# Two transformer layers: softmax attention, FP4 FFN, linear attention, table-coded FFN

A Trainium2 kernel in raw Bass, and a series of changes to it. Each change is traced through the code, then its result is given.

The kernel runs two layers over 2 sequences of 512 tokens: causal rotary attention with 16 heads and an FFN with packed FP4 weights, then linear attention and an FFN whose weights are looked up in a 16-entry table. Each engine has its own instruction stream inside one block, and counted semaphores carry every order between them. Attention goes through 32 units (batch, head) in a software pipeline over `STEPS`: PE projects into PSUM, DVE multiplies by the rotary rows into `turned`, Pool combines these into `rr`, and ACT and Pool split `rr` into a high and a low float16 part. PE then forms each product from three terms, high by high, high by low and low by high. Buffers such as `stage`, `rr`, `rope` and `turned` are used again in later phases for unpacked weights, lookups and attention features.

## The inputs

The reference program's inputs, by name, type and shape:

~~~text
L0_attn_h: float32 [2, 512, 256]
L0_attn_wq: float32 [2048, 256]
L0_attn_bq: float32 [2048]
L0_attn_wk: float32 [2048, 256]
L0_attn_bk: float32 [2048]
L0_attn_wv: float32 [2048, 256]
L0_attn_bv: float32 [2048]
L0_attn_wo: float32 [256, 2048]
L0_attn_bo: float32 [256]
L0_attn_ln_g: float32 [256]
L0_attn_ln_b: float32 [256]
L0_ffn_gate_W_packed: int32 [2048, 128]
L0_ffn_gate_scales: float32 [2048, 8]
L0_ffn_up_W_packed: int32 [2048, 128]
L0_ffn_up_scales: float32 [2048, 8]
L0_ffn_down_W_packed: int32 [256, 1024]
L0_ffn_down_scales: float32 [256, 64]
L1_attn_W_qkv: float32 [768, 256]
L1_attn_W_out: float32 [256, 256]
L1_ffn_lut: float32 [16]
L1_ffn_gate_idx: int32 [688, 256]
L1_ffn_up_idx: int32 [688, 256]
L1_ffn_down_idx: int32 [256, 688]
~~~

## The kernel

This version passes the check below. Parts that the changes do not touch are left out, as marked.

~~~python
from contextlib import ExitStack
import concourse.bass as bass
from concourse import mybir
ALU = mybir.AluOpType
ACT = mybir.ActivationFunctionType
AX_X = mybir.AxisListType.X
F32 = mybir.dt.float32
F16 = mybir.dt.float16
BF16 = mybir.dt.bfloat16
FP8 = mybir.dt.float8e4
I32 = mybir.dt.int32
P = 128
B, S, D = 2, 512, 256
TPB = S // P
KC = D // P
HEADS, DK = 16, 128
HD = HEADS * DK
LN_EPS = 1e-5
MASKED = -1e30
X_SCALE = 16.0
W_SCALE = 256.0
P_SCALE = 64.0
UNITS = B * HEADS
TRI = TPB * (TPB + 1) // 2
W_COLS = 1024
W_PIECES = 4 * HD * KC // W_COLS + 2
W_ORDER = (tuple((w, c * HD) for w in range(3) for c in range(KC)) + ((3, 0), (3, W_COLS))
           + tuple((w, c * HD + W_COLS) for w in range(3) for c in range(KC)) + ((3, 2 * W_COLS), (3, 3 * W_COLS))
           + ((4, 0), (4, W_COLS)))
QK_W = 2 * KC
FIRST_W = 3 * KC
LOWS_AT = {0: (6,), 1: (7,), 2: (8,), 3: (9,), 4: (10,), 5: (11,), 6: (12,), 7: (13,), 8: (14,), 9: (15,), 11: (16,), 13: (17,)}
DVE_LOWS = (6, 8, 10, 12, 14, 16)
RESIDUAL_STEPS = {10: 0, 12: 1}
ALL_POOL_W = tuple(j for j in range(W_PIECES) if j not in DVE_LOWS)
MLP = 2048
M_TILES = MLP // P
NIBBLES = 2
Q_BLOCK = 32
Q_ROWS = Q_BLOCK // NIBBLES
Q_COLS = 512
Q_PIECES = 3 * MLP // Q_COLS
FP4_AS_FP8 = 64.0
DW = 1024
FT = D // P
ATT_SCALE = 16.0
CUM_EPS = 1e-9
OUT1_SCALE = (D // 16) ** -0.5
FFN_SCALE = 1 / W_SCALE
ATT1_SCALE = OUT1_SCALE / (ATT_SCALE * W_SCALE)
INTER = 688
I_TILES = -(-INTER // P)
LUT = 16
GU_COLS = KC * 2 * INTER
DOWN_COLS = I_TILES * D
HALF = P // 2
CHUNKS = tuple((c, min(512, GU_COLS - c)) for c in range(0, GU_COLS, 512)) + tuple(
    (GU_COLS + c, 512) for c in range(0, DOWN_COLS, 512))
LOOKUPS = 2 * len(CHUNKS)
LOOKUP_SLOTS = ((range(0, 4), 0), (range(9, 11), 8), (range(13, 16), 12))
SUMS = ((0, 0), (0, 1), (1, 0), (2, 0), (1, 1), (2, 1), (3, 0), (3, 1))
COPIED = ((0, 0), (0, 1), (2, 0), (3, 0))
NORMS = ((0, 0), (0, 1), (1, 0), (2, 0), (1, 1), (2, 1), (3, 0), (3, 1))
TURNS = ((0, 0), (0, 1), (1, 0), (1, 1), (2, 0), (3, 0), (2, 1), (3, 1))
def sandwich(nc, x_in, wqT, wkT, wvT, woT, bqT, bkT, bvT, bo, gT, bT, ropes, w1T, packed, scales, codes, lut, out):
    with ExitStack() as ctx:
        def sb(name, shape, dt):
            return ctx.enter_context(nc.sbuf_tensor(name, shape, dt))
        def sem(name):
            return ctx.enter_context(nc.semaphore(name))
        bank = [ctx.enter_context(nc.psum_tensor(f"bank{i}", [P, 512], F32)) for i in range(8)]
# ... lines 72 to 83 left out
        eps_out1 = sb("eps_out1", [P, 1], F32)
        unread = sb("unread", [P, 1], F32)
        xT = sb("xT", [P, 2, S], F32)
        stage = sb("stage", [P, 4, W_COLS], F32)
        xTh = sb("xTh", [P, KC, B * S], F16)
        xTl = sb("xTl", [P, KC, B * S], F16)
        identf = sb("identf", [P, P], F32)
        identb = sb("identb", [P, P], BF16)
        maskb = sb("maskb", [P, P], BF16)
        zerob = sb("zerob", [P, 512], BF16)
        wh = [sb(f"w{n}h", [P, 4096], F16) for n in "qkvo"]
        wl = [sb(f"w{n}l", [P, 4096], F16) for n in "qkvo"]
        bias_q = sb("bias_q", [P, HEADS], F32)
        bias_k = sb("bias_k", [P, HEADS], F32)
        bias_v = sb("bias_v", [P, HEADS], F32)
        bo_row = sb("bo_row", [P, D], F32)
        ln_g = sb("ln_g", [P, KC], F32)
        ln_b = sb("ln_b", [P, KC], F32)
        rope = sb("rope", [P, 4, S], F32)
        w1h = sb("w1h", [P, KC, DW], F16)
        w1l = sb("w1l", [P, KC, DW], F16)
        raw = stage[:, 0:2, :].rearrange("p i n -> p (i n)").bitcast(I32).rearrange("p (i n) -> p i n", n=Q_COLS)
        scl = stage[:, 2:4, :].rearrange("p i n -> p (i n)").rearrange("p (i n) -> p i n", n=Q_COLS)
        sign = xT[:, 0, :].bitcast(I32)
        lut_row = sb("lut_row", [P, LUT], F32)
        w2dh = sb("w2dh", [P, DOWN_COLS], F16)
        w2dl = sb("w2dl", [P, DOWN_COLS], F16)
        lut_own = sb("lut_own", [P, LUT // 2], F32)
        lut_h = sb("lut_h", [P, LUT // 2], F16)
        lut_l = sb("lut_l", [P, LUT // 2], F16)
        entry = sb("entry", [P, LUT // 2], F32)
        twice = sb("twice", [P, HALF], F32)
        spread = sb("spread", [P, LUT // 2, P], F16)
        turned = sb("turned", [P, 2, 4, S], F32)
        rr = sb("rr", [P, 2, S], F32)
        qkh = sb("qkh", [P, 2, 2, S], F16)
        qkl = sb("qkl", [P, 2, 2, S], F16)
        vh = sb("vh", [P, 2, S], F16)
        vl = sb("vl", [P, 2, S], F16)
        nmax = sb("nmax", [P, 2, TPB], F32)
        psum_row = sb("psum_row", [P, 2, TPB], F32)
        rinv = sb("rinv", [P, 2, TPB], F32)
        parts = sb("parts", [P, 2 * TRI * P], F16)
        pT = sb("pT", [P, 2, TPB, 2, S], F16)
        oh = sb("oh", [P, 2, S], F16)
        ol = sb("ol", [P, 2, S], F16)
        gel = turned[:, 0, 0:2, :]
        inter = turned[:, 0, 2:4, :]
        spare = turned[:, 1, :, :]
        prob = pT[:, :, :, :, :].rearrange("p w k i n -> p (w k i n)").bitcast(F32).rearrange(
            "p (w k n) -> p w k n", w=2, n=S)
        row_parts = [parts[:, q * (q + 1) * P:(q + 1) * (q + 2) * P].rearrange("p (k i n) -> p k i n", i=2, n=P)
                     for q in range(TPB)]
        ih = [qkh[:, i, 0, :] for i in range(2)]
        il = [qkl[:, i, 0, :] for i in range(2)]
        G_bank, U_bank = S_bank, T_bank
        side_bank = bank[6:8]
        w32 = [rr, rope[:, 0:2, :]]
        bits = [prob[:, 0, 2 * i:2 * i + 2, :].bitcast(I32) for i in range(NIBBLES)]
        idx = xa[:, :, :].rearrange("p t n -> p (t n)").bitcast(I32).rearrange("p (i n) -> p i n", n=512)
        idx16 = xT[:, 1, :].bitcast(F16).rearrange("p (i n) -> p i n", n=512)
        rope16 = spare[:, :, :].rearrange("p f s -> p (f s)").bitcast(F16).rearrange("p (e n) -> p e n", n=512)
        r16 = [a[:, :, :].rearrange("p w s -> p (w s)").bitcast(F16).rearrange("p (e n) -> p e n", n=512) for a in w32]
        hot = [[rope16[:, e, :] for e in range(LUT // 2)], [r16[e // 4][:, e % 4, :] for e in range(LUT // 2)]]
        neg, expo, pos, phi = ([a] * (B * FT - 1) + [z] for a, z in (
            (prob[:, 0, 0:2, :], spare[:, 0:2, :]), (prob[:, 0, 2:4, :], spare[:, 2:4, :]),
            (prob[:, 1, 0:2, :], rr), (prob[:, 1, 2:4, :], rope[:, 0:2, :])))
        kv, kv_sum, k_sum, num, den, att, ones = [stage[:, i // 2, i % 2 * 512:(i % 2 + 1) * 512] for i in range(7)]
        atth = [parts[:, i * S:(i + 1) * S] for i in range(FT)]
        attl = [parts[:, (FT + i) * S:(FT + i + 1) * S] for i in range(FT)]
        fh = [w[:, :].rearrange("p (c n) -> p c n", c=NIBBLES) for w in wh[0:3]]
        fl = [w[:, :].rearrange("p (c n) -> p c n", c=NIBBLES) for w in wl[0:3]]
        s_x = [sem("s_x0"), sem("s_x1")]
        s_small = sem("s_small")
        s_rope = sem("s_rope")
        s_bo = sem("s_bo")
        s_pT = [sem(f"s_pT{q}") for q in range(TPB)]
        g_wl = sem("g_wl")
        s_w = [sem(f"s_w{i}") for i in range(4)]
        s_out = sem("s_out")
        s_raw = [sem(f"s_raw{i}") for i in range(4)]
        s_idx = [sem(f"s_idx{i}") for i in range(4)]
        s_lut = sem("s_lut")
        d_bits = sem("d_bits")
        a_fh = sem("a_fh")
# ... lines 169 to 238 left out
        def w_piece(j):
            return W_ORDER[j]
        def w_high(j):
            w, c0 = w_piece(j)
            return wh[w][:, c0:c0 + W_COLS] if w < 4 else w1h[:, c0 // DW, :]
        def w_low(j):
            w, c0 = w_piece(j)
            return wl[w][:, c0:c0 + W_COLS] if w < 4 else w1l[:, c0 // DW, :]
        def lows_before(j):
            g = sum(i in ALL_POOL_W for i in range(j))
            return j - g, g
        def q_piece(j):
            c0 = j // 3 * Q_COLS
            return j % 3, slice(c0, c0 + Q_COLS)
        def lookup(s):
            c0, n = CHUNKS[s // 2]
            rows = slice(s % 2 * HALF, (s % 2 + 1) * HALF)
            if c0 < GU_COLS:
                return c0, n, rows, wh[3][rows, c0:c0 + n], wl[3][rows, c0:c0 + n]
            return c0, n, rows, w2dh[rows, c0 - GU_COLS:c0 - GU_COLS + n], w2dl[rows, c0 - GU_COLS:c0 - GU_COLS + n]
        def lookups_beside(m):
            for slots, first_lookup in LOOKUP_SLOTS:
                if m in slots:
                    s = first_lookup + 2 * (m - slots[0])
                    return s, s + 1
            return ()
        def unpack_beside(m):
            j = 3 * (m // 4 + 1) + m % 4
            return j if m % 4 < 3 and j < Q_PIECES else None
        def y_event(phase, b):
            k = NORMS.index((phase, b))
            return 2 * B + 2 * k - (b if phase == 3 else 0)
        def turn_bank(phase, b, c):
            return (proj_bank, S_bank[0])[c] if (phase, b) == (1, 0) else side_bank[c]
        def qkv_bank(n, w):
            return side_bank[(3 * (n % FT) + w) % 2]
        def i_rows(m):
            return min(P, INTER - m * P)
        block = ctx.enter_context(nc.Block())
        STEPS = range(-2, UNITS + 2)
        def there(u):
            return 0 <= u < UNITS
        def head(u):
            return u // HEADS, u % HEADS, u % 2
        @block.sync
        def _(sp):
# ... lines 285 to 288 left out
            def load_w(j):
                w, c0 = w_piece(j)
                if j >= 4:
                    by_dve, by_pool = lows_before(j - 3)
                    if j - 4 in ALL_POOL_W:
                        sp.wait_ge(g_wl, by_pool)
                    else:
                        sp.wait_ge(d_wl, by_dve)
# ... lines 297 to 306 left out
            def load_fp4(j):
                w, cols = q_piece(j)
                if j >= 4:
                    sp.wait_ge(g_w32, NIBBLES * (j - 3))
                sp.dma_start(raw[:, j % 4, :], packed[w, :, cols]).then_inc(s_raw[j % 4], 16)
                for g in range(P // Q_ROWS):
                    sp.dma_start(scl[g * Q_ROWS:(g + 1) * Q_ROWS, j % 4, :],
                                 scales[w, g, cols].partition_broadcast(Q_ROWS)).then_inc(s_raw[j % 4], 16)
# ... lines 315 to 323 left out
            for j in range(4):
                load_w(j)
            sp.dma_start(rope[:, :, :], ropes.rearrange("f p s -> p f s")).then_inc(s_rope, 16)
            sp.dma_start(bo_row[:, :], bo.partition_broadcast(P)).then_inc(s_bo, 16)
            for j in range(4, FIRST_W + 4):
                load_w(j)
            for s in STEPS:
# ... lines 331 to 335 left out
                if s == HEADS + 4:
                    sp.dma_start(lut_row[:, :], lut.partition_broadcast(P)).then_inc(s_lut, 16)
                    by_dve, by_pool = lows_before(W_PIECES)
                    sp.wait_ge(d_wl, by_dve)
                    sp.wait_ge(g_wl, by_pool)
                    for j in range(4):
                        load_fp4(j)
# ... lines 343 to 345 left out
            for s in range(LOOKUPS):
# ... lines 347 to 349 left out
                for h in range(2):
                    sp.dma_start(idx[h * HALF:(h + 1) * HALF, s % 4, 0:n], codes[rows, c0:c0 + n]).then_inc(s_idx[s % 4], 16)
            for b in range(B):
                sp.wait_ge(d_x, NORMS.index((3, b)) + 1)
# ... lines 354 to 356 left out
        def _(pool):
# ... lines 358 to 367 left out
                                   pattern=[[-1, P]], channel_multiplier=1).then_inc(g_ident, 1)
            pool.affine_select(out=maskb[:, :], in_=maskb[:, :], compare_op=ALU.is_ge, fill=MASKED, base=0,
                               pattern=[[-1, P]], channel_multiplier=1).then_inc(g_ident, 1)
            pool.wait_ge(g_ident, 3)
            pool.tensor_tensor(twice[:, :], identf[:, 0:HALF], identf[:, HALF:P], ALU.add).then_inc(g_twice, 1)
            def low_w(j):
                pool.wait_ge(a_wh, j + 1)
                pool.tensor_tensor(w_low(j), stage[:, j % 4, :], w_high(j), ALU.subtract).then_inc(g_wl, 1)
            def residual(b):
                pool.wait_ge(s_bo, 16)
                pool.wait_ge(d_nrm, b + 1)
                for t in range(b * TPB, (b + 1) * TPB):
                    last = pool.tensor_tensor(xa[:, t, :], xa[:, t, :], bo_row[:, :], ALU.add)
                last.then_inc(g_res, 1)
            for j in range(FIRST_W):
                low_w(j)
            def rotate(u):
                b, h, p = head(u)
                for w in range(2):
                    pool.wait_ge(d_rope, 2 * u + w + 1)
                    if u:
                        pool.wait_ge(g_qkl, 2 * u - 1 + w)
                    pool.tensor_tensor(rr[:, w, :], turned[:, p, 2 * w, :], turned[:, p, 2 * w + 1, :],
                                       ALU.add).then_inc(g_rot, 1)
            def low_qk(u):
                b, h, p = head(u)
                for w in range(2):
                    pool.wait_ge(a_qkh, 2 * u + w + 1)
                    pool.tensor_tensor(qkl[:, p, w, :], rr[:, w, :], qkh[:, p, w, :], ALU.subtract).then_inc(g_qkl, 1)
            def step(s):
                if there(s + 1):
                    rotate(s + 1)
                    low_qk(s + 1)
                for j in LOWS_AT.get(s, ()):
                    if j in ALL_POOL_W:
                        low_w(j)
                if s in RESIDUAL_STEPS:
                    residual(RESIDUAL_STEPS[s])
            def scaled(j):
                pool.wait_ge(d_bits, 2 * j + 2)
                if j >= 2:
                    pool.wait_ge(d_fl, NIBBLES * (j - 1))
                for c in range(NIBBLES):
                    code = bits[j % 2][:, c, :].bitcast(FP8).rearrange("p (n e) -> p n e", e=4)[:, :, 0]
                    pool.tensor_tensor(w32[j % 2][:, c, :], code, scl[:, j % 4, :], ALU.mult).then_inc(g_w32, 1)
            def low_inter(n, rows=P):
                pool.wait_ge(a_ih, n + 1)
                pool.tensor_tensor(il[n % 2][0:rows, :], inter[0:rows, n % 2, :], ih[n % 2][0:rows, :],
                                   ALU.subtract).then_inc(g_il, 1)
            def features(n):
                for w in range(2):
                    pool.wait_ge(a_expo, 2 * n + w + 1)
                    pool.tensor_tensor(phi[n][:, w, :], pos[n][:, w, :], expo[n][:, w, :], ALU.add).then_inc(g_phi, 1)
            def numerator(n):
                pool.wait_ge(d_cum, n + 1)
                pool.tensor_tensor(num, phi[n][:, 0, :], kv_sum, ALU.mult).then_inc(g_num, 1)
            def low_att(n):
                pool.wait_ge(a_atth, n + 1)
                pool.tensor_tensor(attl[n % FT], att, atth[n % FT], ALU.subtract).then_inc(g_attl, 1)
            for s in STEPS:
                step(s)
            pool.wait_ge(g_qkl, 2 * UNITS)
            for j in range(3):
                scaled(j)
# ... lines 432 to 463 left out
        def _(act):
            def std_of(event, eps=eps_ln):
                act.wait_ge(d_var, event + 1)
                act.activation(std[:, :], mv[:, :, 1], ACT.Sqrt, bias=eps[:, 0:1]).then_inc(a_std, 1)
            def std_y(phase, b):
                std_of(y_event(phase, b), eps_ln if (phase, b) in COPIED else eps_out1 if phase == 2 else eps_ffn)
            def std_x(phase, b):
                std_of(y_event(phase, b) + 1)
            act.wait_ge(g_const, 7)
            def high_xT0(b):
                for c in range(KC):
                    act.wait_ge(d_xT, b * KC + c + 1)
                    act.activation(xTh[:, c, b * S:(b + 1) * S], xT[:, c, :], ACT.Copy).then_inc(a_xTh, 1)
            def high_w(j):
                act.wait_ge(s_w[j % 4], 16 * (j // 4 + 1))
                last = act.activation(w_high(j), stage[:, j % 4, :], ACT.Copy, scale=W_SCALE)
                if j in ALL_POOL_W:
                    last = act.activation(stage[:, j % 4, :], stage[:, j % 4, :], ACT.Copy, scale=W_SCALE)
                last.then_inc(a_wh, 1)
            def table(func):
                act.activation(unread[:, :], eps_ln[:, :], func)
# ... lines 485 to 495 left out
            def exp(u, q):
                b, h, p = head(u)
                row = row_bank[q][:, 0:(q + 1) * P]
                act.wait_ge(d_max, TPB * u + q + 1)
                act.activation(row, row, ACT.Exp, bias=nmax[:, p, q:q + 1],
                               accum_out=psum_row[:, p, q:q + 1]).then_inc(a_exp, 1)
            def high_p(u, q):
                b, h, p = head(u)
                if q == 0:
                    act.wait_ge(d_rinv, 2 * u + 2)
                if u:
                    act.wait_ge(s_pT[q], 16 * u)
                act.activation(row_parts[q][:, :, 0, :], row_bank[q][:, 0:(q + 1) * P].rearrange("p (k n) -> p k n", n=P),
                               ACT.Copy, scale=rinv[:, p, q:q + 1]).then_inc(a_ph, 1)
            def high_qk(u, w):
                b, h, p = head(u)
                act.wait_ge(g_rot, 2 * u + w + 1)
                if u >= 2:
                    act.wait_ge(t_S, TPB * (u - 1))
                act.activation(qkh[:, p, w, :], rr[:, w, :], ACT.Copy).then_inc(a_qkh, 1)
            def high_v(u):
                b, h, p = head(u)
                act.wait_ge(t_v, u + 1)
                act.activation(vh[:, p, :], o_bank[:, :], ACT.Copy, scale=1 / (X_SCALE * W_SCALE)).then_inc(a_vh, 1)
            def high_o(u):
                b, h, p = head(u)
                act.wait_ge(t_pv, u + 1)
                if u >= 2:
                    act.wait_ge(t_op, u - 1)
                act.activation(oh[:, p, :], o_bank[:, :], ACT.Identity, bias=bias_v[:, h:h + 1]).then_inc(a_oh, 1)
            def step(s):
                if there(s - 2):
# ... lines 528 to 552 left out
            def high_fp4(j):
                w, cols = q_piece(j)
                for c in range(NIBBLES):
                    act.wait_ge(g_w32, NIBBLES * j + c + 1)
                    act.activation(fh[w][:, c, cols], w32[j % 2][:, c, :], ACT.Copy, scale=W_SCALE * FP4_AS_FP8).then_inc(a_fh, 1)
            def high_xT(phase, b):
                for c in range(KC):
                    act.wait_ge(t_xT, TURNS.index((phase, b)) * KC + c + 1)
                    act.activation(xTh[:, c, b * S:(b + 1) * S], turn_bank(phase, b, c)[:, :], ACT.Copy, scale=X_SCALE).then_inc(a_xTh, 1)
            def looked_up(s):
                c0, n, rows, w_h, w_l = lookup(s)
                act.wait_ge(t_lut, s + 1)
                act.activation(w_h, side_bank[1 - s % 2][0:HALF, 0:n], ACT.Copy)
                act.activation(w_l, side_bank[1 - s % 2][HALF:P, 0:n], ACT.Copy).then_inc(a_w2, 1)
# ... lines 567 to 577 left out
            def exponents(n):
                for w in range(2):
                    act.wait_ge(t_qkv, 3 * n + w + 1)
                    if n:
                        act.wait_ge(g_phi, 2 * (n - 1) + w + 1)
                    act.activation(pos[n][:, w, :], qkv_bank(n, w)[:, :], ACT.Relu, scale=1 / (X_SCALE * W_SCALE)).then_inc(a_pos, 1)
                for w in range(2):
                    act.wait_ge(d_neg, 2 * n + w + 1)
                    act.activation(expo[n][:, w, :], neg[n][:, w, :], ACT.Exp, scale=1 / (X_SCALE * W_SCALE)).then_inc(a_expo, 1)
            def high_att(n):
                act.wait_ge(d_att, n + 1)
                if n >= FT:
                    act.wait_ge(t_out1, n // FT)
                act.activation(atth[n % FT], att, ACT.Copy).then_inc(a_atth, 1)
# ... lines 592 to 600 left out
            def beside_first(m):
                if m == 0:
                    high_fp4(2)
                if m == 2:
                    std_y(0, 1)
                if m == 9:
                    std_x(0, 1)
            def beside_second(m):
                if m == 1:
                    std_x(1, 0)
                if m == 12:
                    std_y(2, 0)
                if m == 13:
                    std_x(2, 0)
# ... lines 615 to 626 left out
            def beside_fourth(m):
                if m == 1:
                    std_y(3, 0)
# ... lines 630 to 663 left out
        def _(dve):
            for e in range(LUT // 2):
                for h in range(2):
                    dve.memset(entry[h * HALF:(h + 1) * HALF, e:e + 1], float(2 * e + h)).then_inc(d_entry, 1)
            dve.wait_ge(d_entry, LUT)
            def spread_of(event, src):
                for t in range(TPB):
                    last = dve.bn_stats(stats[:, t, :], src[t])
                last.then_inc(d_bn, 1)
                dve.wait_ge(d_bn, event + 1)
                for t in range(TPB):
                    last = dve.bn_aggr(mv[:, t, :], stats[:, t, :])
                last.then_inc(d_var, 1)
            def rstd_of(event):
                dve.wait_ge(a_std, event + 1)
                dve.reciprocal(rstd[:, :], std[:, :]).then_inc(d_rstd, 1)
                dve.wait_ge(d_rstd, event + 1)
            def normalised(dst, src):
                for t in range(TPB):
                    last = dve.tensor_scalar(dst[t], src[t], mv[:, t, 0:1], rstd[:, t:t + 1], ALU.subtract, ALU.mult)
                return last
            def row_tiles(a, b):
                return [a[:, b * TPB + t, :] for t in range(TPB)]
            def first_norm(b):
                dve.wait_ge(s_x[b], 16)
                spread_of(2 * b, row_tiles(x, b))
                rstd_of(2 * b)
                normalised(row_tiles(xa, b), row_tiles(x, b)).then_inc(d_z, 1)
            def second_spread(b):
                dve.wait_ge(d_z, b + 1)
                spread_of(2 * b + 1, row_tiles(xa, b))
            def second_norm(b):
                rstd_of(2 * b + 1)
                normalised(row_tiles(nrm, b), row_tiles(xa, b)).then_inc(d_nrm, 1)
            def turned_x0(b):
                for c in range(KC):
                    n = b * KC + c
                    dve.wait_ge(t_xT, n + 1)
                    dve.tensor_scalar(xT[:, c, :], T_bank[c][:, :], ln_g[:, c:c + 1], ln_b[:, c:c + 1],
                                      ALU.mult, ALU.add).then_inc(d_xT, 1)
            def low_xT0(b):
                for c in range(KC):
                    dve.wait_ge(a_xTh, b * KC + c + 1)
                    dve.tensor_tensor(xTl[:, c, b * S:(b + 1) * S], xT[:, c, :], xTh[:, c, b * S:(b + 1) * S],
                                      ALU.subtract).then_inc(d_xTl, 1)
            def prepare(s):
                for j in LOWS_AT.get(s, ()):
                    if j in DVE_LOWS:
                        dve.wait_ge(a_wh, j + 1)
                        dve.scalar_tensor_tensor(out=w_low(j), in0=stage[:, j % 4, :], scalar=W_SCALE, in1=w_high(j),
                                                 op0=ALU.mult, op1=ALU.subtract).then_inc(d_wl, 1)
            first_norm(0)
            second_spread(0)
            second_norm(0)
            dve.wait_ge(s_small, 16 * 5)
            for v, scale in ((ln_g, X_SCALE), (ln_b, X_SCALE), (bias_v, P_SCALE), (bias_q, X_SCALE * W_SCALE),
                             (bias_k, X_SCALE * W_SCALE)):
                dve.tensor_scalar(v[:, :], v[:, :], scale, None, ALU.mult).then_inc(d_vec, 1)
            dve.wait_ge(d_vec, 5)
            turned_x0(0)
# ... lines 724 to 726 left out
            def unpacked(j):
                r, (low, high) = raw[:, j % 4, :], (bits[j % 2][:, c, :] for c in range(NIBBLES))
                dve.wait_ge(s_raw[j % 4], 16 * (1 + P // Q_ROWS) * (j // 4 + 1))
                if j >= 2:
                    dve.wait_ge(g_w32, NIBBLES * (j - 1))
                if j:
                    dve.wait_ge(d_bits, 2 * j)
                dve.tensor_scalar(low, r, 2, 0x1C, ALU.logical_shift_left, ALU.bitwise_and)
                dve.tensor_scalar(high, r, 2, 0x1C, ALU.logical_shift_right, ALU.bitwise_and)
                dve.tensor_scalar(sign, r, 4, 0x80, ALU.logical_shift_left, ALU.bitwise_and).then_inc(d_bits, 1)
            def signed(j):
                r, (low, high) = raw[:, j % 4, :], (bits[j % 2][:, c, :] for c in range(NIBBLES))
                dve.wait_ge(d_bits, 2 * j + 1)
                dve.tensor_tensor(low, low, sign, ALU.bitwise_or)
                dve.scalar_tensor_tensor(out=high, in0=r, scalar=0x80, in1=high,
                                         op0=ALU.bitwise_and, op1=ALU.bitwise_or).then_inc(d_bits, 1)
            def top(u, q):
                b, h, p = head(u)
                dve.wait_ge(t_S, TPB * u + q + 1)
                dve.tensor_reduce(nmax[:, p, q:q + 1], row_bank[q][:, 0:(q + 1) * P], AX_X, ALU.max,
                                  negate=True).then_inc(d_max, 1)
            def rotate(u, w):
                b, h, p = head(u)
                bias = (bias_q, bias_k)[w][:, h:h + 1]
                dve.wait_ge(t_proj, 2 * u + w + 1)
                if u >= 2:
                    dve.wait_ge(g_rot, 2 * (u - 1))
                dve.scalar_tensor_tensor(out=turned[:, p, 2 * w, :], in0=proj_bank[:, :], scalar=bias, in1=rope[:, 2 * w, :],
                                         op0=ALU.add, op1=ALU.mult)
                low, high = slice(0, HALF), slice(HALF, P)
                dve.scalar_tensor_tensor(out=turned[low, p, 2 * w + 1, :], in0=proj_bank[high, :], scalar=bias[high, :],
                                         in1=rope[high, 2 * w + 1, :], op0=ALU.add, op1=ALU.mult)
                dve.scalar_tensor_tensor(out=turned[high, p, 2 * w + 1, :], in0=proj_bank[low, :], scalar=bias[low, :],
                                         in1=rope[low, 2 * w + 1, :], op0=ALU.add, op1=ALU.mult).then_inc(d_rope, 1)
            def inverse(u):
                b, h, p = head(u)
                dve.wait_ge(a_exp, TPB * (u + 1))
                dve.reciprocal(rinv[:, p, :], psum_row[:, p, :]).then_inc(d_rinv, 1)
                dve.wait_ge(d_rinv, 2 * u + 1)
                dve.tensor_scalar(rinv[:, p, :], rinv[:, p, :], P_SCALE, None, ALU.mult).then_inc(d_rinv, 1)
            def low_p(u, q):
                b, h, p = head(u)
                dve.wait_ge(a_ph, TPB * u + q + 1)
                dve.scalar_tensor_tensor(out=row_parts[q][:, :, 1, :],
                                         in0=row_bank[q][:, 0:(q + 1) * P].rearrange("p (k n) -> p k n", n=P),
                                         scalar=rinv[:, p, q:q + 1], in1=row_parts[q][:, :, 0, :],
                                         op0=ALU.mult, op1=ALU.subtract).then_inc(d_pl, 1)
            def low_v(u):
                b, h, p = head(u)
                dve.wait_ge(a_vh, u + 1)
                dve.scalar_tensor_tensor(out=vl[:, p, :], in0=o_bank[:, :], scalar=1 / (X_SCALE * W_SCALE), in1=vh[:, p, :],
                                         op0=ALU.mult, op1=ALU.subtract).then_inc(d_vl, 1)
            def low_o(u):
                b, h, p = head(u)
                dve.wait_ge(a_oh, u + 1)
                dve.scalar_tensor_tensor(out=ol[:, p, :], in0=o_bank[:, :], scalar=bias_v[:, h:h + 1], in1=oh[:, p, :],
                                         op0=ALU.add, op1=ALU.subtract).then_inc(d_ol, 1)
            def step(s):
                if there(s):
# ... lines 786 to 820 left out
            def row_tile(banks, t):
                return banks[t // 2][:, t % 2 * D:t % 2 * D + D]
            def block_out(phase, b):
                if (phase, b) not in COPIED:
                    return [row_tile(side_bank if phase == 2 else acc_bank, t) for t in range(TPB)]
                src = nrm if (phase, b) == (3, 0) else y
                return [src[:, t, :] for t in range(TPB)]
            def take_sums(phase, b, banks, scale):
                for t, dst in enumerate(block_out(phase, b)):
                    if phase:
# ... lines 831 to 835 left out
                dve.wait_ge(d_acc, SUMS.index((phase, b)) + 1)
            def add(phase, b):
                k = NORMS.index((phase, b))
                rstd_of(y_event(phase, b))
# ... lines 840 to 846 left out
                rows = x[:, b * TPB:(b + 1) * TPB, :]
                dve.tensor_tensor(rows, rows, y[:, :, :], ALU.add).then_inc(d_x, 1)
            def spread_of_x(phase, b):
                dve.wait_ge(d_x, NORMS.index((phase, b)) + 1)
                spread_of(y_event(phase, b) + 1, row_tiles(x, b))
            def norm(phase, b):
                rstd_of(y_event(phase, b) + 1)
                normalised(row_tiles(nrm, b), row_tiles(x, b)).then_inc(d_nrm, 1)
            def attention_sums(b):
                dve.wait_ge(t_op, HEADS * (b + 1))
                dve.wait_ge(g_res, b + 1)
                take_sums(0, b, acc_bank, 1 / (P_SCALE * W_SCALE))
            def low_fp4(j):
                w, cols = q_piece(j)
                for c in range(NIBBLES):
                    dve.wait_ge(a_fh, NIBBLES * j + c + 1)
                    dve.scalar_tensor_tensor(out=fl[w][:, c, cols], in0=w32[j % 2][:, c, :], scalar=W_SCALE * FP4_AS_FP8,
                                             in1=fh[w][:, c, cols], op0=ALU.mult, op1=ALU.subtract).then_inc(d_fl, 1)
            def low_xT(phase, b):
                for c in range(KC):
                    dve.wait_ge(a_xTh, TURNS.index((phase, b)) * KC + c + 1)
                    dve.scalar_tensor_tensor(out=xTl[:, c, b * S:(b + 1) * S], in0=turn_bank(phase, b, c)[:, :], scalar=X_SCALE,
                                             in1=xTh[:, c, b * S:(b + 1) * S],
                                             op0=ALU.mult, op1=ALU.subtract).then_inc(d_xTl, 1)
            def lut_spread():
                dve.wait_ge(s_lut, 16)
# ... lines 873 to 879 left out
                dve.wait_ge(d_lut, 2)
                dve.tensor_tensor(lut_l[:, :], lut_own[:, :], lut_h[:, :], ALU.subtract).then_inc(d_lut, 1)
                dve.wait_ge(d_lut, 3)
                for e in range(LUT // 2):
# ... lines 884 to 898 left out
            def product_of(n, rows=P):
# ... lines 900 to 903 left out
                dve.scalar_tensor_tensor(out=inter[0:rows, n % 2, :], in0=U_bank[n % 2][0:rows, :],
                                         scalar=1 / (X_SCALE * W_SCALE), in1=gel[0:rows, n % 2, :],
                                         op0=ALU.mult, op1=ALU.mult).then_inc(d_inter, 1)
            def negatives(n):
                for w in range(2):
                    dve.wait_ge(a_pos, 2 * n + w + 1)
                    dve.tensor_scalar(neg[n][:, w, :], qkv_bank(n, w)[:, :], 0.0, None, ALU.min).then_inc(d_neg, 1)
            def denominator(n):
                dve.wait_ge(g_phi, 2 * n + 2)
                dve.tensor_tensor_scan(k_sum, ones, phi[n][:, 1, :], 0.0, ALU.mult, ALU.add).then_inc(d_den, 1)
                dve.wait_ge(d_den, 4 * n + 1)
                if n:
                    dve.wait_ge(d_att, n)
                dve.tensor_tensor(den, phi[n][:, 0, :], k_sum, ALU.mult).then_inc(d_den, 1)
                dve.wait_ge(d_den, 4 * n + 2)
                dve.tensor_scalar(den, den, CUM_EPS, None, ALU.add).then_inc(d_den, 1)
                dve.wait_ge(d_den, 4 * n + 3)
                dve.reciprocal(den, den).then_inc(d_den, 1)
            def weighted(n):
                dve.wait_ge(t_qkv, 3 * n + 3)
                dve.wait_ge(g_phi, 2 * n + 2)
                dve.scalar_tensor_tensor(out=kv, in0=qkv_bank(n, 2)[:, :], scalar=ATT_SCALE / (X_SCALE * W_SCALE),
                                         in1=phi[n][:, 1, :], op0=ALU.mult, op1=ALU.mult).then_inc(d_kv, 1)
                dve.wait_ge(d_kv, n + 1)
                if n:
                    dve.wait_ge(g_num, n)
                dve.tensor_tensor_scan(kv_sum, ones, kv, 0.0, ALU.mult, ALU.add).then_inc(d_cum, 1)
            def attend(n):
                dve.wait_ge(d_den, 4 * n + 4)
                dve.wait_ge(g_num, n + 1)
                if n:
                    dve.wait_ge(g_attl, n)
                dve.tensor_tensor(att, num, den, ALU.mult).then_inc(d_att, 1)
# ... lines 937 to 1051 left out
        def _(pe):
            def product(dst, lhs, rhs, start, stop, skip=False):
                terms = ((lhs[0], rhs[0]), (lhs[0], rhs[1]), (lhs[1], rhs[0]))
                for i, (l, r) in enumerate(terms):
                    last = pe.matmul(dst, l, r, start=start and i == 0, stop=stop and i == 2, skip_group_check=skip)
                return last
            pe.wait_ge(g_ident, 3)
            def turn_norm0(b):
                pe.wait_ge(d_nrm, b + 1)
                for c in range(KC):
                    for t in range(TPB):
                        last = pe.transpose(T_bank[c][:, t * P:(t + 1) * P], nrm[:, b * TPB + t, c * P:(c + 1) * P],
                                            identf[:, :])
                    last.then_inc(t_xT, 1)
            def keep_warm(n):
                with pe.Fori(0, n):
                    for _ in range(4):
                        pe.matmul(S_bank[1][:, :], identb[:, :], zerob[:, :], start=True, stop=True)
# ... lines 1070 to 1073 left out
            def lows_done(j):
                by_dve, by_pool = lows_before(j + 1)
                if j in ALL_POOL_W:
                    pe.wait_ge(g_wl, by_pool)
                else:
                    pe.wait_ge(d_wl, by_dve)
# ... lines 1080 to 1143 left out
            def step(s):
# ... lines 1145 to 1162 left out
                if s == UNITS:
                    pe.wait_ge(d_rope, 2 * UNITS)
                    pe.wait_ge(d_pl, TPB * UNITS)
                    turn_norm(1, 0, even_odd)
                if there(s - 1):
                    weigh(s - 1)
            def open_sums():
                for a in acc_bank:
                    pe.matmul(a[:, :], identb[:, :], zerob[:, :], start=True, stop=False, skip_group_check=True)
# ... lines 1172 to 1180 left out
            def x_parts(b, c):
                return [a[:, c, b * S:(b + 1) * S] for a in (xTh, xTl)]
            def even_odd(c):
                return slice(c, D, NIBBLES)
            def halves(c):
                return slice(c * P, (c + 1) * P)
            def look_up(s):
# ... lines 1188 to 1249 left out
            def row_tile(t):
                return acc_bank[t // 2][:, t % 2 * D:t % 2 * D + D]
            def fp4_weights(b):
                def weights(w, m, c):
                    if b == 0 and m % 4 == 0 and c == 0:
                        pe.wait_ge(d_fl, NIBBLES * (m // 4 * 3 + w + 1))
                    if w < 2:
                        return [f[w][:, c, m * P:(m + 1) * P] for f in (fh, fl)]
                    return [f[2][:, m % NIBBLES, m // NIBBLES * D:(m // NIBBLES + 1) * D] for f in (fh, fl)]
                return weights
            def table_weights(w, m, c):
                if w < 2:
                    o = (c * 2 + w) * INTER + m * P
                    return [a[:, o:o + i_rows(m)] for a in (wh[3], wl[3])]
                return [a[0:i_rows(m), m * D:(m + 1) * D] for a in (w2dh, w2dl)]
            def beside_first(k):
                if k == 26:
                    turn_norm(1, 1, even_odd)
# ... lines 1268 to 1281 left out
            def beside_third(k):
                if k == 4:
                    turn_norm(2, 1, halves)
                for i, slot in enumerate((5, 5, 7, 7, 7, 9)):
                    if k == slot:
                        project1(1, i)
# ... lines 1288 to 1298 left out
            pe.wait_ge(d_xTl, (TURNS.index((1, 1)) + 1) * KC)
            pe.wait_ge(g_wl, len(ALL_POOL_W))
            for m in range(M_TILES):
                gate_up(run2 + m, m, 1, fp4_weights(1), all_rows, beside_second)
# ... lines 1303 to 1313 left out
            out_project1(1)
            down(run4 - 1, I_TILES - 1, None, table_weights, i_rows)
            pe.wait_ge(d_acc, SUMS.index((2, 1)) + 1)
            turn_norm(3, 1, halves)
            pe.wait_ge(d_xTl, (TURNS.index((3, 1)) + 1) * KC)
            for m in range(I_TILES):
                gate_up(run4 + m, m, 1, table_weights, i_rows, lambda k: None)
                if m:
                    down(run4 + m - 1, m - 1, (3, 0), table_weights, i_rows)
            down(run4 + I_TILES - 1, I_TILES - 1, None, table_weights, i_rows)
def kernel(**inputs):
    import numpy as np
    import concourse.bacc as bacc
    from concourse.bass_utils import run_bass_kernel_spmd
    a = {k: np.asarray(v) for k, v in inputs.items()}
    f32 = np.float32
    theta = f32(1.0) / np.power(f32(10000.0), np.arange(0, DK, 2, dtype=f32) / f32(DK))
    angle = (np.arange(S, dtype=np.float32)[None, :] * np.concatenate([theta, theta])[:, None]).astype(np.float64)
    turned = np.where(np.arange(DK)[:, None] < DK // 2, 1.0, -1.0) * np.sin(angle)
    scale = np.array([1.0 / np.sqrt(DK)] * 2 + [1.0] * 2)[:, None, None] / (X_SCALE * W_SCALE)
    ropes = (np.stack([np.cos(angle), turned] * 2) * scale).astype(np.float32)
    def by_hidden(w):
        rows = w.shape[0]
        return w.reshape(rows, MLP // (NIBBLES * P), P, NIBBLES).transpose(0, 1, 3, 2).reshape(rows, MLP)
    def by_row(w, rows):
        return w.reshape(-1, rows, w.shape[1]).transpose(1, 0, 2).reshape(rows, -1)
    gate_up = np.concatenate([a["L1_ffn_gate_idx"].T, a["L1_ffn_up_idx"].T], axis=1)
    down = np.concatenate([a["L1_ffn_down_idx"].T, np.zeros((I_TILES * P - INTER, D), a["L1_ffn_down_idx"].dtype)])
    arrays = {
        "x": a["L0_attn_h"],
        "wqT": a["L0_attn_wq"].T, "wkT": a["L0_attn_wk"].T, "wvT": a["L0_attn_wv"].T, "woT": a["L0_attn_wo"].T,
        "bqT": a["L0_attn_bq"].reshape(HEADS, DK).T, "bkT": a["L0_attn_bk"].reshape(HEADS, DK).T,
        "bvT": a["L0_attn_bv"].reshape(HEADS, DK).T, "bo": a["L0_attn_bo"],
        "gT": a["L0_attn_ln_g"].reshape(KC, P).T, "bT": a["L0_attn_ln_b"].reshape(KC, P).T,
        "ropes": ropes,
        "w1T": np.concatenate([a["L1_attn_W_qkv"].T, a["L1_attn_W_out"].T], axis=1),
        "packed": np.stack([by_hidden(a["L0_ffn_gate_W_packed"].T), by_hidden(a["L0_ffn_up_W_packed"].T),
                            by_row(a["L0_ffn_down_W_packed"].T, P)]),
        "scales": np.stack([by_hidden(a["L0_ffn_gate_scales"].T), by_hidden(a["L0_ffn_up_scales"].T),
                            by_row(a["L0_ffn_down_scales"].T, P // Q_ROWS)]),
        "codes": np.concatenate([by_row(gate_up, P), by_row(down, P)], axis=1),
        "lut": a["L1_ffn_lut"],
    }
    arrays = {f"in_{k}": np.ascontiguousarray(v) for k, v in arrays.items()}
    nc = bacc.Bacc("TRN2", target_bir_lowering=False, num_devices=1)
    args = [nc.dram_tensor(k, v.shape, mybir.dt.from_np(v.dtype), kind="ExternalInput").ap() for k, v in arrays.items()]
    args.append(nc.dram_tensor("out", (B, S, D), F32, kind="ExternalOutput").ap())
    sandwich(nc, *args)
    return run_bass_kernel_spmd(nc, [arrays], core_ids=[0]).results[0]["out"]
~~~

## The check

Each version is built for the chip and then run in the instruction-level simulator with its race detector on. The run must end, and the outputs must be finite and agree with the reference within bounds. A version can fail by a data race (a PSUM bank conflict among them), a semaphore race, a deadlock, NaN or inf, wrong values, a read of memory that it has not written, or a refusal by the build. The simulator fills memory that was never written with NaN and refuses most reads of bytes that still belong to an earlier tile.

## Change 1, to the kernel above

~~~diff
--- before.py
+++ after.py
@@ -99,7 +99,7 @@
         bo_row = sb("bo_row", [P, D], F32)
         ln_g = sb("ln_g", [P, KC], F32)
         ln_b = sb("ln_b", [P, KC], F32)
-        rope = sb("rope", [P, 4, S], F32)
+        rope = sb("rope", [P, 2, S], F32)
         w1h = sb("w1h", [P, KC, DW], F16)
         w1l = sb("w1l", [P, KC, DW], F16)
         raw = stage[:, 0:2, :].rearrange("p i n -> p (i n)").bitcast(I32).rearrange("p (i n) -> p i n", n=Q_COLS)
@@ -138,16 +138,16 @@
         il = [qkl[:, i, 0, :] for i in range(2)]
         G_bank, U_bank = S_bank, T_bank
         side_bank = bank[6:8]
-        w32 = [rr, rope[:, 0:2, :]]
+        w32 = [rr, rope]
         bits = [prob[:, 0, 2 * i:2 * i + 2, :].bitcast(I32) for i in range(NIBBLES)]
         idx = xa[:, :, :].rearrange("p t n -> p (t n)").bitcast(I32).rearrange("p (i n) -> p i n", n=512)
         idx16 = xT[:, 1, :].bitcast(F16).rearrange("p (i n) -> p i n", n=512)
         rope16 = spare[:, :, :].rearrange("p f s -> p (f s)").bitcast(F16).rearrange("p (e n) -> p e n", n=512)
-        r16 = [a[:, :, :].rearrange("p w s -> p (w s)").bitcast(F16).rearrange("p (e n) -> p e n", n=512) for a in w32]
+        r16 = [a[:, :, :].rearrange("p w s -> p (w s)").bitcast(F16).rearrange("p (e n) -> p e n", n=512) for a in (rr, rope)]
         hot = [[rope16[:, e, :] for e in range(LUT // 2)], [r16[e // 4][:, e % 4, :] for e in range(LUT // 2)]]
         neg, expo, pos, phi = ([a] * (B * FT - 1) + [z] for a, z in (
             (prob[:, 0, 0:2, :], spare[:, 0:2, :]), (prob[:, 0, 2:4, :], spare[:, 2:4, :]),
-            (prob[:, 1, 0:2, :], rr), (prob[:, 1, 2:4, :], rope[:, 0:2, :])))
+            (prob[:, 1, 0:2, :], rr), (prob[:, 1, 2:4, :], rope)))
         kv, kv_sum, k_sum, num, den, att, ones = [stage[:, i // 2, i % 2 * 512:(i % 2 + 1) * 512] for i in range(7)]
         atth = [parts[:, i * S:(i + 1) * S] for i in range(FT)]
         attl = [parts[:, (FT + i) * S:(FT + i + 1) * S] for i in range(FT)]
@@ -383,14 +383,21 @@
                 low_w(j)
             def rotate(u):
                 b, h, p = head(u)
-                for w in range(2):
-                    pool.wait_ge(d_rope, 2 * u + w + 1)
-                    if u:
-                        pool.wait_ge(g_qkl, 2 * u - 1 + w)
-                    pool.tensor_tensor(rr[:, w, :], turned[:, p, 2 * w, :], turned[:, p, 2 * w + 1, :],
-                                       ALU.add).then_inc(g_rot, 1)
+                low, high = slice(0, HALF), slice(HALF, P)
+                cos_a, sin_a, cos_b, sin_b = (turned[:, p, i, :] for i in range(4))
+                pool.wait_ge(d_rope, 2 * u + 2)
+                if u:
+                    pool.wait_ge(g_qkl, 2 * u)
+                pieces = [j for k in range(u - 1) for j in LOWS_AT.get(k, ()) if j in ALL_POOL_W]
+                pool.wait_ge(g_wl, FIRST_W + len(pieces))
+                if u - 2 in RESIDUAL_STEPS:
+                    pool.wait_ge(g_res, RESIDUAL_STEPS[u - 2] + 1)
+                for w, part in enumerate((low, high)):
+                    pool.tensor_tensor(rr[low, w, :], cos_a[part], sin_b[part], ALU.subtract)
+                    pool.tensor_tensor(rr[high, w, :], cos_b[part], sin_a[part], ALU.add).then_inc(g_rot, 1)
             def low_qk(u):
                 b, h, p = head(u)
+                pool.wait_ge(g_rot, 2 * u + 2)
                 for w in range(2):
                     pool.wait_ge(a_qkh, 2 * u + w + 1)
                     pool.tensor_tensor(qkl[:, p, w, :], rr[:, w, :], qkh[:, p, w, :], ALU.subtract).then_inc(g_qkl, 1)
@@ -751,13 +758,10 @@
                 dve.wait_ge(t_proj, 2 * u + w + 1)
                 if u >= 2:
                     dve.wait_ge(g_rot, 2 * (u - 1))
-                dve.scalar_tensor_tensor(out=turned[:, p, 2 * w, :], in0=proj_bank[:, :], scalar=bias, in1=rope[:, 2 * w, :],
+                dve.scalar_tensor_tensor(out=turned[:, p, 2 * w, :], in0=proj_bank[:, :], scalar=bias, in1=rope[:, 0, :],
                                          op0=ALU.add, op1=ALU.mult)
-                low, high = slice(0, HALF), slice(HALF, P)
-                dve.scalar_tensor_tensor(out=turned[low, p, 2 * w + 1, :], in0=proj_bank[high, :], scalar=bias[high, :],
-                                         in1=rope[high, 2 * w + 1, :], op0=ALU.add, op1=ALU.mult)
-                dve.scalar_tensor_tensor(out=turned[high, p, 2 * w + 1, :], in0=proj_bank[low, :], scalar=bias[low, :],
-                                         in1=rope[low, 2 * w + 1, :], op0=ALU.add, op1=ALU.mult).then_inc(d_rope, 1)
+                dve.scalar_tensor_tensor(out=turned[:, p, 2 * w + 1, :], in0=proj_bank[:, :], scalar=bias, in1=rope[:, 1, :],
+                                         op0=ALU.add, op1=ALU.mult).then_inc(d_rope, 1)
             def inverse(u):
                 b, h, p = head(u)
                 dve.wait_ge(a_exp, TPB * (u + 1))
@@ -1329,9 +1333,13 @@
     f32 = np.float32
     theta = f32(1.0) / np.power(f32(10000.0), np.arange(0, DK, 2, dtype=f32) / f32(DK))
     angle = (np.arange(S, dtype=np.float32)[None, :] * np.concatenate([theta, theta])[:, None]).astype(np.float64)
-    turned = np.where(np.arange(DK)[:, None] < DK // 2, 1.0, -1.0) * np.sin(angle)
-    scale = np.array([1.0 / np.sqrt(DK)] * 2 + [1.0] * 2)[:, None, None] / (X_SCALE * W_SCALE)
-    ropes = (np.stack([np.cos(angle), turned] * 2) * scale).astype(np.float32)
+    scale = np.where(np.arange(DK)[:, None] < DK // 2, 1.0 / np.sqrt(DK), 1.0) / (X_SCALE * W_SCALE)
+    ropes = np.stack([np.cos(angle) * scale, np.sin(angle) * scale]).astype(np.float32)
+    def by_half(q, k):
+        halves = np.stack([a.reshape(HEADS, NIBBLES, DK // NIBBLES, -1) for a in (q, k)], axis=2)
+        return halves[:, 0].reshape(HD, -1), halves[:, 1].reshape(HD, -1)
+    w_first, w_second = by_half(a["L0_attn_wq"], a["L0_attn_wk"])
+    b_first, b_second = by_half(a["L0_attn_bq"], a["L0_attn_bk"])
     def by_hidden(w):
         rows = w.shape[0]
         return w.reshape(rows, MLP // (NIBBLES * P), P, NIBBLES).transpose(0, 1, 3, 2).reshape(rows, MLP)
@@ -1341,8 +1349,8 @@
     down = np.concatenate([a["L1_ffn_down_idx"].T, np.zeros((I_TILES * P - INTER, D), a["L1_ffn_down_idx"].dtype)])
     arrays = {
         "x": a["L0_attn_h"],
-        "wqT": a["L0_attn_wq"].T, "wkT": a["L0_attn_wk"].T, "wvT": a["L0_attn_wv"].T, "woT": a["L0_attn_wo"].T,
-        "bqT": a["L0_attn_bq"].reshape(HEADS, DK).T, "bkT": a["L0_attn_bk"].reshape(HEADS, DK).T,
+        "wqT": w_first.T, "wkT": w_second.T, "wvT": a["L0_attn_wv"].T, "woT": a["L0_attn_wo"].T,
+        "bqT": b_first.reshape(HEADS, DK).T, "bkT": b_second.reshape(HEADS, DK).T,
         "bvT": a["L0_attn_bv"].reshape(HEADS, DK).T, "bo": a["L0_attn_bo"],
         "gT": a["L0_attn_ln_g"].reshape(KC, P).T, "bT": a["L0_attn_ln_b"].reshape(KC, P).T,
         "ropes": ropes,
~~~

This change regroups the query and key projection weights and biases by rotary half, shrinks `rope` to two rows, and moves the cross-half combination from the Vector engine into Pool's `rotate`. Two things are to be checked: whether the `g_rot`, `g_qkl`, `g_wl` and `g_res` waits order every access to `turned` and `rr`, and whether `rr[:, w, :]` holds the rotated query or key under the new layout.

DVE's `rotate` increments `d_rope` once per `w`; Pool waits for both. DVE refills the same `p` two units later, behind its `g_rot` wait. Each `g_rot` increment covers its pair: the Trainium skill (GPSIMD Engine Reference) has a core finish its share before its next instruction, and completion needs all eight cores. The four instructions write separate quarters of `rr`. `pool.wait_ge(g_qkl, 2 * u)` ends the previous unit's `low_qk` reads, which follow ACT's read through `a_qkh`. `low_qk` issues only once all four are counted in `g_rot`. The `g_wl` and `g_res` waits name issued work: at `u` = 12, 11 pieces and one residual. Every access is ordered.

`by_half` fills `proj_bank` with the first query half q1 over k1 for `w` = 0, and q2 over k2 for `w` = 1. So `rr[low, 0, :]` is q1 cos − q2 sin and `rr[high, 0, :]` q2 cos + q1 sin; index 1 takes `high`, giving k likewise. `scale` puts 1/sqrt(128) on partitions 0-63, which hold only q.

Verdict: it passes the check.

Result: the version passed the check.

## Change 2, on top of change 1

~~~diff
--- before.py
+++ after.py
@@ -1349,8 +1349,8 @@
     down = np.concatenate([a["L1_ffn_down_idx"].T, np.zeros((I_TILES * P - INTER, D), a["L1_ffn_down_idx"].dtype)])
     arrays = {
         "x": a["L0_attn_h"],
-        "wqT": w_first.T, "wkT": w_second.T, "wvT": a["L0_attn_wv"].T, "woT": a["L0_attn_wo"].T,
-        "bqT": b_first.reshape(HEADS, DK).T, "bkT": b_second.reshape(HEADS, DK).T,
+        "wqT": a["L0_attn_wq"].T, "wkT": a["L0_attn_wk"].T, "wvT": a["L0_attn_wv"].T, "woT": a["L0_attn_wo"].T,
+        "bqT": a["L0_attn_bq"].reshape(HEADS, DK).T, "bkT": a["L0_attn_bk"].reshape(HEADS, DK).T,
         "bvT": a["L0_attn_bv"].reshape(HEADS, DK).T, "bo": a["L0_attn_bo"],
         "gT": a["L0_attn_ln_g"].reshape(KC, P).T, "bT": a["L0_attn_ln_b"].reshape(KC, P).T,
         "ropes": ropes,
~~~

This change passes the query and key weights and biases to the kernel in their original head order instead of the `by_half` order. Two things are to be checked: whether each half of `proj_bank` holds the rows that Pool's `rotate` combines into `rr`, and whether the per-partition `scale` in `ropes` applies the `1 / sqrt(DK)` factor to exactly the query values.

In DVE's `rotate`, `w` = 0 goes with `bias_q` and the query projection, `w` = 1 with `bias_k` and the key's. In plain order a head's 128 query rows are the first half q1, then q2. So `cos_a` and `sin_a` hold q1 on partitions 0-63 and q2 on 64-127, while `cos_b` and `sin_b` hold k1 and k2. Pool's first pass has `part` = `low`: `rr[low, 0, :]` becomes q1 cos − k1 sin, and `rr[high, 0, :]` becomes k1 cos + q1 sin. The second pass, with `high`, mixes q2 with k2 in the same way. Neither slice is a rotated query or key.

The host's `scale` is, over a common divisor, 1/sqrt(128) on rows below 64 and 1 on the others, and both `w` read the same two `rope` rows. The factor therefore lands on q1 and k1 and misses q2. This second fault enters the same values, which the mixing alone already spoils.

No semaphore is touched and nothing becomes infinite. The attention scores are finite but are not query times key, and the output is wrong.

Verdict: it gives wrong values.

Result: the version gave wrong values.

~~~text
output 0 (2, 512, 256): relative error 5.239e-01 (under 2e-2 is asked for); farthest at (0, 26, 124): -3.7108235359191895 for 3.2578318119049072
~~~

## Change 3, on top of change 1

~~~diff
--- before.py
+++ after.py
@@ -138,7 +138,7 @@
         il = [qkl[:, i, 0, :] for i in range(2)]
         G_bank, U_bank = S_bank, T_bank
         side_bank = bank[6:8]
-        w32 = [rr, rope]
+        w32 = [rr, rope[:, 0:2, :]]
         bits = [prob[:, 0, 2 * i:2 * i + 2, :].bitcast(I32) for i in range(NIBBLES)]
         idx = xa[:, :, :].rearrange("p t n -> p (t n)").bitcast(I32).rearrange("p (i n) -> p i n", n=512)
         idx16 = xT[:, 1, :].bitcast(F16).rearrange("p (i n) -> p i n", n=512)
@@ -147,7 +147,7 @@
         hot = [[rope16[:, e, :] for e in range(LUT // 2)], [r16[e // 4][:, e % 4, :] for e in range(LUT // 2)]]
         neg, expo, pos, phi = ([a] * (B * FT - 1) + [z] for a, z in (
             (prob[:, 0, 0:2, :], spare[:, 0:2, :]), (prob[:, 0, 2:4, :], spare[:, 2:4, :]),
-            (prob[:, 1, 0:2, :], rr), (prob[:, 1, 2:4, :], rope)))
+            (prob[:, 1, 0:2, :], rr), (prob[:, 1, 2:4, :], rope[:, 0:2, :])))
         kv, kv_sum, k_sum, num, den, att, ones = [stage[:, i // 2, i % 2 * 512:(i % 2 + 1) * 512] for i in range(7)]
         atth = [parts[:, i * S:(i + 1) * S] for i in range(FT)]
         attl = [parts[:, (FT + i) * S:(FT + i + 1) * S] for i in range(FT)]
@@ -383,21 +383,14 @@
                 low_w(j)
             def rotate(u):
                 b, h, p = head(u)
-                low, high = slice(0, HALF), slice(HALF, P)
-                cos_a, sin_a, cos_b, sin_b = (turned[:, p, i, :] for i in range(4))
-                pool.wait_ge(d_rope, 2 * u + 2)
-                if u:
-                    pool.wait_ge(g_qkl, 2 * u)
-                pieces = [j for k in range(u - 1) for j in LOWS_AT.get(k, ()) if j in ALL_POOL_W]
-                pool.wait_ge(g_wl, FIRST_W + len(pieces))
-                if u - 2 in RESIDUAL_STEPS:
-                    pool.wait_ge(g_res, RESIDUAL_STEPS[u - 2] + 1)
-                for w, part in enumerate((low, high)):
-                    pool.tensor_tensor(rr[low, w, :], cos_a[part], sin_b[part], ALU.subtract)
-                    pool.tensor_tensor(rr[high, w, :], cos_b[part], sin_a[part], ALU.add).then_inc(g_rot, 1)
+                for w in range(2):
+                    pool.wait_ge(d_rope, 2 * u + w + 1)
+                    if u:
+                        pool.wait_ge(g_qkl, 2 * u - 1 + w)
+                    pool.tensor_tensor(rr[:, w, :], turned[:, p, 2 * w, :], turned[:, p, 2 * w + 1, :],
+                                       ALU.add).then_inc(g_rot, 1)
             def low_qk(u):
                 b, h, p = head(u)
-                pool.wait_ge(g_rot, 2 * u + 2)
                 for w in range(2):
                     pool.wait_ge(a_qkh, 2 * u + w + 1)
                     pool.tensor_tensor(qkl[:, p, w, :], rr[:, w, :], qkh[:, p, w, :], ALU.subtract).then_inc(g_qkl, 1)
~~~

This change returns Pool's `rotate` to one full-height addition per `w`, drops the `g_rot` wait in `low_qk`, and writes `rope` as `rope[:, 0:2, :]` in two places. Two things are to be checked: whether adding `turned[:, p, 2 * w, :]` and `turned[:, p, 2 * w + 1, :]` yields the rotated query or key, and whether the remaining `g_qkl` waits protect `rr[:, w, :]` from early overwriting.

`by_half` still groups the weights, so `proj_bank` holds the first query half q1 over k1 for `w` = 0, and q2 over k2 for `w` = 1. DVE's `rotate` still multiplies the whole bank by `rope[:, 0, :]` (cos) and `rope[:, 1, :]` (plain sin). Pool's sum at `w` = 0 is then q1 (cos + sin) on partitions 0-63 and k1 (cos + sin) on 64-127; at `w` = 1 it is the same with q2 and k2. The rotated query needs q1 cos − q2 sin and q2 cos + q1 sin. No addition joins q1 with q2, and each slice holds half a query above half a key.

`low_qk` reads `rr[:, w, :]` after `a_qkh` reaches `2 * u + w + 1`, which ACT posts after the matching `g_rot`. The next unit's write to slice `w` waits for `g_qkl` at `2 * u - 1 + w`, exactly that slice's last read. Nothing is overwritten early, and `rope[:, 0:2, :]` is all of the two-row `rope`. The kernel ends with finite but wrong attention scores and output.

Verdict: it gives wrong values.

Result: the version gave wrong values.

~~~text
output 0 (2, 512, 256): relative error 5.413e-01 (under 2e-2 is asked for); farthest at (0, 197, 181): 2.1719861030578613 for -4.018448352813721
~~~
